# First version of the fused adjacency residual-norm kernel: raw engine programs with hand-placed semaphores, and one batch's tail interleaved into the next batch's symmetrisation

A Trainium2 kernel in raw Bass, reviewed for correctness before it was run.

## The reference

~~~python
import numpy as np
import jax
import jax.numpy as jnp
def _softmax(x, axis=-1):
    return jax.nn.softmax(x, axis=axis)
def _gelu(x):
    return jax.nn.gelu(x, approximate=True)
def _silu(x):
    return jax.nn.silu(x)
def _sigmoid(x):
    return jax.nn.sigmoid(x)
def _layernorm(x, axis=-1, eps=1e-05):
    m = jnp.mean(x, axis=axis, keepdims=True)
    v = jnp.var(x, axis=axis, keepdims=True)
    return (x - m) / jnp.sqrt(v + eps)
def _scatter_add(tgt, idx, src, axis=0):
    return tgt.at[idx].add(src)
def _segment_sum(src, seg, n):
    return jax.ops.segment_sum(src, seg, n)
kernel_name = 'mk_adj_resnorm_d1_adj_r2_4c9645'
def setup_inputs(seed: int=0):
    np.random.seed(seed)
    _w = jnp.asarray
    def _rec_inputs():
        import jax
        import jax.numpy as jnp
        _gk = jax.random.key(seed)
        x = -0.000929 + 1 * jax.random.normal(jax.random.fold_in(_gk, 1), (8, 2048, 64), jnp.float32)
        _w = (1.0 + jnp.arange(2048, dtype=jnp.float32)) ** (-0.5)
        _w = _w / _w.mean()
        _pij = jnp.clip(0.0078125 * _w[:, None] * _w[None, :], 0.0, 1.0)
        _a = jax.random.uniform(jax.random.fold_in(_gk, 2), (8, 2048, 2048)) < _pij
        _a = jnp.logical_or(_a, jnp.eye(2048, dtype=bool))
        _af = _a.astype(jnp.float32)
        _af = _af * jax.random.uniform(jax.random.fold_in(_gk, 3), (8, 2048, 2048), jnp.float32, 0.05, 1)
        adj = _af
        return (x, adj)
    x, adj = _rec_inputs()
    def _L0_gnn_setup():
        import jax, jax.numpy as jnp
        import numpy as np
        B, N, C, R = (4, 2048, 64, 16)
        EPS = 1e-12
        key = jax.random.key(seed)
        k_x, k_w, k_u = jax.random.split(key, 3)
        x = jax.random.normal(k_x, (B, N, C), dtype=jnp.float32)
        W = jax.random.uniform(k_w, (B, N, N), dtype=jnp.float32)
        U = 0.01 * jax.random.normal(k_u, (N, R), dtype=jnp.float32)
        w_scale = jnp.asarray(1.0, dtype=jnp.float32)
        return {'x': x, 'W': W, 'U': U, 'w_scale': w_scale}
    _L0_gnn_all = _L0_gnn_setup()
    _L0_gnn_in = {k: v for k, v in _L0_gnn_all.items() if k in ('U', 'w_scale')}
    del _L0_gnn_all
    return {'x': x, 'adj': adj, 'L0_gnn_U': _L0_gnn_in['U'], 'L0_gnn_w_scale': _L0_gnn_in['w_scale']}
def reference(x, adj, L0_gnn_U, L0_gnn_w_scale):
    import jax
    import jax.numpy as jnp
    def _L0_gnn_ref(x, W, U, w_scale):
        import jax, jax.numpy as jnp
        import numpy as np
        B, N, C, R = (4, 2048, 64, 16)
        EPS = 1e-12
        Ws = 0.5 * (W + jnp.swapaxes(W, -1, -2))
        A = jax.nn.sigmoid(U @ U.T)
        K = Ws * A[None, :, :]
        deg = jnp.maximum(K.sum(axis=-1), EPS)
        d = jax.lax.rsqrt(deg)
        K = K * d[:, :, None] * d[:, None, :]
        return w_scale * jnp.einsum('bnm,bmc->bnc', K, x)
    x = _layernorm(x + _L0_gnn_ref(x, adj, L0_gnn_U, L0_gnn_w_scale), axis=-1)
    return x
_drawn_inputs = setup_inputs
def setup_inputs(seed=0):
    import zlib
    import numpy as np
    out = dict(_drawn_inputs(seed))
    spreads = {}
    factors = {'L0_gnn_U': 64.0}
    for name, (base, spread) in spreads.items():
        noise = np.random.default_rng([zlib.crc32(name.encode()), seed]).standard_normal(out[name].shape)
        drawn = base * np.exp(spread * noise) if base else spread * noise
        out[name] = jnp.asarray(drawn.astype(out[name].dtype))
    for name, factor in factors.items():
        out[name] = (out[name] * factor).astype(out[name].dtype)
    return out
~~~

## The kernel

A first version; none has passed the check yet.

The kernel keeps one batch's whole 2048×2048 adjacency matrix in SBUF. It symmetrises the upper blocks with PE transposes, multiplies by a sigmoid gate computed once, and mirrors the result into the lower blocks while row sums give the degrees. The products K·Z, the turn back to node layout, the residual add and the layer norm of batch b-1 are spread through the fills and mirrors of batch b, so that PE, ACT, DVE, Pool and the DMA queue stay busy. Placement constants such as `COPY_AFTER_MIRROR` and `TURN_AFTER_FILL` set where each piece of the older batch's tail runs in each engine's program.

~~~python
import concourse.bass as bass
from concourse import mybir
from contextlib import ExitStack
def adjacency_resnorm_kernel(nc: bass.Bass, x: bass.AP, adj: bass.AP, U: bass.AP, w_scale: bass.AP, out: bass.AP):
    f32 = mybir.dt.float32
    ALU = mybir.AluOpType
    ACT = mybir.ActivationFunctionType
    AX = mybir.AxisListType
    P = 128
    B, N, C = x.shape
    R = U.shape[1]
    T = N // P
    W = 4
    NS = T // W
    CH = W * P
    EPS_DEG = 1e-12
    EPS_LN = 1e-5
    UNITS = [(I, S) for S in range(NS) for I in range(S + 1)]
    SUPERS = [sb for I, S in UNITS for sb in ([(I, S), (S, I)] if I < S else [(S, S)])]
    FILLS = [(u, W * I + g, max(W * I + g, W * S), W * (S + 1) - max(W * I + g, W * S))
             for u, (I, S) in enumerate(UNITS) for g in range(W)]
    MIRRORS = [(u, W * S + g, W * I, W if I < S else g, I if I < S else NS)
               for u, (I, S) in enumerate(UNITS) for g in range(W) if I < S or g]
    NF, NM, NSB, NU = len(FILLS), len(MIRRORS), len(SUPERS), len(UNITS)
    def joins_before(m):
        u, j, _, n, slot = MIRRORS[m]
        return W * u + (n if slot == NS else W)
    MIRRORS_AFTER = [[] for _ in range(NF)]
    for m, (u, j, _, _, _) in enumerate(MIRRORS):
        MIRRORS_AFTER[min(W * (u + 1) + j % W, NF - 1)].append(m)
    EARLY, MIDDLE = 4, 9
    PAIRS_BEFORE = [[] for _ in range(NF + 1)]
    for k in range(NSB):
        for h in range(2):
            if k < EARLY:
                at = 0
            elif k < MIDDLE:
                at = 1 + (2 * (k - EARLY) + h) * 11 // (2 * (MIDDLE - EARLY))
            else:
                at = 12 + (2 * (k - MIDDLE) + h) * 12 // (2 * (NSB - MIDDLE))
            PAIRS_BEFORE[at].append((k, h))
    COPY_AFTER_MIRROR, TURN_AFTER_FILL, HALF_AFTER_MIRROR = 20, 26, 23
    SCALE_AFTER_JOIN, MEAN_AFTER_JOIN, SQUARES_AFTER_JOIN, RSTD_AFTER_JOIN = 28, 31, 35, 37
    ROOT_AFTER_MIRROR = 32
    a_at = [P * sum(T - r for r in range(i)) for i in range(T)]
    ctx = ExitStack()
    with ctx:
        def sb(name, shape):
            return ctx.enter_context(nc.sbuf_tensor(name, shape, f32))
        def sem(name):
            return ctx.enter_context(nc.semaphore(name))
        K = sb("K", [P, T, N])
        A = sb("A", [P, P * T * (T + 1) // 2])
        X = sb("X", [P, T, C])
        Z = sb("Z", [P, T, C])
        YT = sb("YT", [P, N])
        H = sb("H", [P, T, C])
        UT = YT
        U4 = K[:, T - 1, :].rearrange("p (t q r) -> p t q r", t=T, q=4)
        SQ = YT[:, 0:T * C].rearrange("p (t c) -> p t c", c=C)
        ident = sb("ident", [P, P])
        u_in = sb("u_in", [P, T, R])
        deg_parts = sb("deg_parts", [P, T, NS + 1])
        deg = sb("deg", [P, T])
        deg_c = sb("deg_c", [P, T])
        deg_root = sb("deg_root", [P, T])
        dinv = sb("dinv", [P, T])
        ws = sb("ws", [P, 1])
        ws_half = sb("ws_half", [P, 1])
        s_out = sb("s_out", [P, T])
        total = sb("total", [P, T])
        mean = sb("mean", [P, T])
        sq_sum = sb("sq_sum", [P, T])
        std = sb("std", [P, T])
        rstd = sb("rstd", [P, T])
        eps_ln = sb("eps_ln", [P, 1])
        Y = ctx.enter_context(nc.psum_tensor("Y", [P, NS, CH], f32))
        FB = ctx.enter_context(nc.psum_tensor("FB", [P, 2, CH], f32))
        MB = ctx.enter_context(nc.psum_tensor("MB", [P, 2, CH], f32))
        YN = Y[:, :, :].rearrange("p s (t c) -> p (s t) c", c=P)
        w_loaded = [sem(f"w_loaded{u}") for u in range(NU)]
        x_loaded = sem("x_loaded")
        u_loaded = sem("u_loaded")
        ws_loaded = sem("ws_loaded")
        const_made = sem("const_made")
        u4_made = sem("u4_made")
        ut_turned = sem("ut_turned")
        ut_made = sem("ut_made")
        logits_made = sem("logits_made")
        a_made = sem("a_made")
        fill_done = sem("fill_done")
        add_done = sem("add_done")
        join_done = sem("join_done")
        mirror_done = sem("mirror_done")
        copy_done = sem("copy_done")
        deg_step = sem("deg_step")
        root_done = sem("root_done")
        ws_made = sem("ws_made")
        z_ready = sem("z_ready")
        s_ready = sem("s_ready")
        super_done = sem("super_done")
        yt_copied = sem("yt_copied")
        y_turned = sem("y_turned")
        half_copied = sem("half_copied")
        h_step = sem("h_step")
        hp_step = sem("hp_step")
        std_done = sem("std_done")
        h_free = sem("h_free")
        DEG_STEPS, H_STEPS, HP_STEPS, CONSTS = 3, 6, 4, 5
        x_v = x.rearrange("b (t p) c -> b p t c", p=P)
        out_v = out.rearrange("b (t p) c -> b p t c", p=P)
        adj_v = adj.rearrange("b (t p) m -> b p t m", p=P)
        def by_node(v, t0=0, t1=T):
            return v[:, t0:t1].unsqueeze(2).broadcast_to([P, t1 - t0, C])
        block = ctx.enter_context(nc.Block())
        @block.sync
        def _(sp):
            sp.dma_start(u_in[:, :, :], U.rearrange("(t p) r -> p t r", p=P)).then_inc(u_loaded, 16)
            def loads(b, first):
                for k, (r, c) in enumerate(SUPERS):
                    if not first:
                        sp.wait_ge(super_done, (b - 1) * NSB + k + 1)
                    elif r == NS - 1 and c == 0:
                        sp.wait_ge(ut_turned, NS)
                    u = UNITS.index((min(r, c), max(r, c)))
                    sp.dma_start(K[:, W * r:W * (r + 1), CH * c:CH * (c + 1)],
                                 adj_v[b, :, W * r:W * (r + 1), CH * c:CH * (c + 1)]).then_inc(w_loaded[u], 16)
                if not first:
                    sp.wait_ge(hp_step, (b - 1) * HP_STEPS + 1)
                sp.dma_start(X[:, :, :], x_v[b]).then_inc(x_loaded, 16)
            def store(b):
                sp.wait_ge(hp_step, b * HP_STEPS + 4)
                sp.dma_start(out_v[b], H[:, :, :]).then_inc(h_free, 16)
            loads(0, True)
            sp.dma_start(ws[:, :], w_scale.broadcast_to([P, 1])).then_inc(ws_loaded, 16)
            with sp.Fori(1, B) as b:
                loads(b, False)
                store(b - 1)
            store(B - 1)
            sp.wait_ge(h_free, 16 * (B + 1))
        @block.gpsimd
        def _(pool):
            pool.memset(ident[:, :], 0.0).then_inc(const_made, 1)
            pool.memset(K[:, T - 1, :], 0.0).then_inc(const_made, 1)
            pool.memset(deg_parts[:, :, :], 0.0).then_inc(const_made, 1)
            pool.memset(eps_ln[:, :], EPS_LN).then_inc(const_made, 1)
            pool.wait_ge(const_made, 4)
            pool.affine_select(out=ident[:, :], in_=ident[:, :], compare_op=ALU.not_equal, fill=1.0, base=0,
                               pattern=[[-1, P]], channel_multiplier=1).then_inc(const_made, 1)
            pool.memset(H[:, :, :], 0.0).then_inc(h_free, 16)
            with pool.Fori(0, B) as b:
                pool.wait_ge(h_step, b * H_STEPS + 2)
                pool.wait_ge(x_loaded, b * 16 + 16)
                pool.tensor_tensor(H[:, :, :], H[:, :, :], X[:, :, :], ALU.add).then_inc(hp_step, 1)
                pool.wait_ge(h_step, b * H_STEPS + 4)
                pool.tensor_tensor(H[:, :, :], H[:, :, :], by_node(mean), ALU.subtract).then_inc(hp_step, 1)
                pool.wait_ge(hp_step, b * HP_STEPS + 2)
                pool.tensor_tensor(SQ, H[:, :, :], H[:, :, :], ALU.mult).then_inc(hp_step, 1)
                pool.wait_ge(h_step, b * H_STEPS + 6)
                pool.tensor_tensor(H[:, :, :], H[:, :, :], by_node(rstd), ALU.mult).then_inc(hp_step, 1)
        @block.scalar
        def _(act):
            for c in range(NS):
                act.wait_ge(ut_turned, c + 1)
                act.activation(UT[:, CH * c:CH * (c + 1)], Y[:, c, :], ACT.Copy).then_inc(ut_made, 1)
            def sigmoids(u):
                act.wait_ge(logits_made, u + 1)
                for g in range(W):
                    _, i, j0, n = FILLS[W * u + g]
                    at = a_at[i] + P * (j0 - i)
                    act.activation(A[:, at:at + P * n], Y[:, g, 0:P * n], ACT.Sigmoid).then_inc(a_made, 1)
            def copy_mirror(b, m):
                _, j, i0, n, part = MIRRORS[m]
                act.wait_ge(mirror_done, b * NM + m + 1)
                act.activation(K[:, j, P * i0:P * (i0 + n)], MB[:, m % 2, 0:P * n], ACT.Copy,
                               accum_out=deg_parts[:, j, part:part + 1]).then_inc(copy_done, 1)
            def copy_products(b):
                act.wait_ge(super_done, b * NSB + NSB)
                for c in range(NS):
                    act.activation(YT[:, CH * c:CH * (c + 1)], Y[:, c, :], ACT.Copy).then_inc(yt_copied, 1)
            def copy_half(b):
                act.wait_ge(y_turned, b + 1)
                act.wait_ge(h_free, b * 16 + 16)
                act.activation(H[:, :, :], YN[:, :, C:2 * C], ACT.Copy).then_inc(half_copied, 1)
            def deviation(b):
                act.wait_ge(h_step, b * H_STEPS + 5)
                act.activation(std[:, :], sq_sum[:, :], ACT.Sqrt, bias=eps_ln[:, 0:1],
                               scale=1.0 / C).then_inc(std_done, 1)
            def batch(b, first):
                if first:
                    sigmoids(0)
                    sigmoids(1)
                for m in range(NM):
                    if first and m % W == 0 and m // W + 2 < NU:
                        sigmoids(m // W + 2)
                    copy_mirror(b, m)
                    if not first and m == COPY_AFTER_MIRROR:
                        copy_products(b - 1)
                    if not first and m == HALF_AFTER_MIRROR:
                        copy_half(b - 1)
                    if not first and m == ROOT_AFTER_MIRROR:
                        deviation(b - 1)
                act.wait_ge(deg_step, b * DEG_STEPS + 2)
                act.activation(deg_root[:, :], deg_c[:, :], ACT.Sqrt).then_inc(root_done, 1)
            act.wait_ge(const_made, CONSTS)
            batch(0, True)
            with act.Fori(1, B) as b:
                batch(b, False)
            copy_products(B - 1)
            copy_half(B - 1)
            deviation(B - 1)
        @block.vector
        def _(dve):
            dve.wait_ge(u_loaded, 16)
            dve.wait_ge(const_made, CONSTS)
            for q in range(4):
                dve.tensor_copy(U4[:, :, q, 0:R], u_in[:, :, :]).then_inc(u4_made, 1)
            def add(b, n):
                _, i, j0, w = FILLS[n]
                row = K[:, i, P * j0:P * (j0 + w)]
                dve.wait_ge(fill_done, b * NF + n + 1)
                dve.tensor_tensor(row, FB[:, n % 2, 0:P * w], row, ALU.add).then_inc(add_done, 1)
            def join(b, n, first):
                u, i, j0, w = FILLS[n]
                row = K[:, i, P * j0:P * (j0 + w)]
                at = a_at[i] + P * (j0 - i)
                S = UNITS[u][1]
                if first:
                    dve.wait_ge(a_made, n + 1)
                dve.wait_ge(add_done, b * NF + n + 1)
                dve.tensor_tensor_reduce(out=row, in0=row, in1=A[:, at:at + P * w], scale=1.0, scalar=0.0,
                                         op0=ALU.mult, op1=ALU.add,
                                         accum_out=deg_parts[:, i, S:S + 1]).then_inc(join_done, 1)
            def scale_products(b):
                dve.wait_ge(half_copied, b + 1)
                dve.tensor_tensor(H[:, :, :], YN[:, :, 0:C], H[:, :, :], ALU.add).then_inc(h_step, 1)
                dve.wait_ge(h_step, b * H_STEPS + 1)
                dve.wait_ge(s_ready, b + 1)
                dve.tensor_tensor(H[:, :, :], H[:, :, :], by_node(s_out), ALU.mult).then_inc(h_step, 1)
            def means(b):
                dve.wait_ge(hp_step, b * HP_STEPS + 1)
                dve.tensor_reduce(total[:, :], H[:, :, :], AX.X, ALU.add).then_inc(h_step, 1)
                dve.wait_ge(h_step, b * H_STEPS + 3)
                dve.tensor_scalar(mean[:, :], total[:, :], 1.0 / C, None, ALU.mult).then_inc(h_step, 1)
            def square_sums(b):
                dve.wait_ge(hp_step, b * HP_STEPS + 3)
                dve.tensor_reduce(sq_sum[:, :], SQ, AX.X, ALU.add).then_inc(h_step, 1)
            def inverse_deviation(b):
                dve.wait_ge(std_done, b + 1)
                dve.reciprocal(rstd[:, :], std[:, :]).then_inc(h_step, 1)
            def degrees(b):
                dve.wait_ge(copy_done, b * NM + NM)
                dve.wait_ge(join_done, b * NF + NF)
                dve.tensor_reduce(deg[:, :], deg_parts[:, :, :], AX.X, ALU.add).then_inc(deg_step, 1)
                dve.wait_ge(deg_step, b * DEG_STEPS + 1)
                dve.tensor_scalar(deg_c[:, :], deg[:, :], 0.5, EPS_DEG, ALU.mult, ALU.max).then_inc(deg_step, 1)
                dve.wait_ge(root_done, b + 1)
                dve.reciprocal(dinv[:, :], deg_root[:, :]).then_inc(deg_step, 1)
                dve.wait_ge(deg_step, b * DEG_STEPS + 3)
                dve.wait_ge(x_loaded, b * 16 + 16)
                for r in range(NS):
                    t0, t1 = W * r, W * (r + 1)
                    dve.tensor_tensor(Z[:, t0:t1, :], X[:, t0:t1, :], by_node(dinv, t0, t1),
                                      ALU.mult).then_inc(z_ready, 1)
                dve.tensor_scalar(s_out[:, :], dinv[:, :], ws_half[:, 0:1], None, ALU.mult).then_inc(s_ready, 1)
            def batch(b, first):
                add(b, 0)
                for n in range(NF):
                    if n + 1 < NF:
                        add(b, n + 1)
                    join(b, n, first)
                    if not first and n == SCALE_AFTER_JOIN:
                        scale_products(b - 1)
                    if not first and n == MEAN_AFTER_JOIN:
                        means(b - 1)
                    if not first and n == SQUARES_AFTER_JOIN:
                        square_sums(b - 1)
                    if not first and n == RSTD_AFTER_JOIN:
                        inverse_deviation(b - 1)
                if first:
                    dve.wait_ge(ws_loaded, 16)
                    dve.tensor_scalar(ws_half[:, :], ws[:, :], 0.5, None, ALU.mult).then_inc(ws_made, 1)
                    dve.wait_ge(ws_made, 1)
                degrees(b)
            batch(0, True)
            with dve.Fori(1, B) as b:
                batch(b, False)
            scale_products(B - 1)
            means(B - 1)
            square_sums(B - 1)
            inverse_deviation(B - 1)
        @block.tensor
        def _(pe):
            pe.wait_ge(const_made, CONSTS)
            pe.wait_ge(u4_made, 4)
            for t in range(T):
                last = pe.transpose(Y[:, t // W, P * (t % W):P * (t % W + 1)], K[:, T - 1, P * t:P * (t + 1)],
                                    ident[:, :])
                if t % W == W - 1:
                    last.then_inc(ut_turned, 1)
            def logits(u):
                if u == 0:
                    pe.wait_ge(ut_made, NS)
                else:
                    pe.wait_ge(a_made, W * u)
                for g in range(W):
                    _, i, j0, n = FILLS[W * u + g]
                    rows = slice(32 * g, 32 * g + R)
                    last = pe.matmul(Y[:, g, 0:P * n], UT[rows, P * i:P * (i + 1)], UT[rows, P * j0:P * (j0 + n)],
                                     start=True, stop=True)
                last.then_inc(logits_made, 1)
            def fill(b, n):
                u, i, j0, w = FILLS[n]
                I, S = UNITS[u]
                if n % W == 0:
                    pe.wait_ge(w_loaded[u], (b + 1) * (32 if I < S else 16))
                if n >= 2 or not isinstance(b, int):
                    pe.wait_ge(add_done, b * NF + n - 1)
                for k in range(w):
                    last = pe.transpose(FB[:, n % 2, P * k:P * (k + 1)], K[:, j0 + k, P * i:P * (i + 1)], ident[:, :])
                last.then_inc(fill_done, 1)
            def mirror(b, m):
                u, j, i0, w, part = MIRRORS[m]
                pe.wait_ge(join_done, b * NF + joins_before(m))
                if m >= 2 or not isinstance(b, int):
                    pe.wait_ge(copy_done, b * NM + m - 1)
                for k in range(w):
                    last = pe.transpose(MB[:, m % 2, P * k:P * (k + 1)], K[:, i0 + k, P * j:P * (j + 1)], ident[:, :])
                last.then_inc(mirror_done, 1)
            def product_pair(b, k, h):
                r, c = SUPERS[k]
                visits = [q for q, (_, cc) in enumerate(SUPERS) if cc == c]
                if h == 0:
                    pe.wait_ge(z_ready, b * NS + r + 1)
                for i in (W * r + 2 * h, W * r + 2 * h + 1):
                    half = slice(C * (i % 2), C * (i % 2) + C)
                    last = pe.matmul(Y[half, c, :], Z[:, i, :], K[:, i, CH * c:CH * (c + 1)],
                                     start=(k == visits[0] and h == 0), stop=(k == visits[-1] and h == 1))
                if h == 1:
                    last.then_inc(super_done, 1)
            def turn_products(b):
                for c in range(NS):
                    pe.wait_ge(yt_copied, b * NS + c + 1)
                    for t in range(W * c, W * (c + 1)):
                        last = pe.transpose(YN[:, t, :], YT[:, P * t:P * (t + 1)], ident[:, :])
                last.then_inc(y_turned, 1)
            def batch(b, first):
                for n in range(NF):
                    if not first:
                        for k, h in PAIRS_BEFORE[n]:
                            product_pair(b - 1, k, h)
                    if first and n % W == 0 and n // W + 1 < NU:
                        logits(n // W + 1)
                    fill(b, n)
                    for m in MIRRORS_AFTER[n]:
                        mirror(b, m)
                    if not first and n == TURN_AFTER_FILL:
                        turn_products(b - 1)
            logits(0)
            batch(0, True)
            with pe.Fori(1, B) as b:
                batch(b, False)
            for k in range(NSB):
                for h in range(2):
                    product_pair(B - 1, k, h)
            turn_products(B - 1)
_INS = ["x", "adj", "L0_gnn_U", "L0_gnn_w_scale"]
def kernel(**inputs):
    import numpy as _np
    import concourse.bacc as _bacc
    from concourse import mybir as _mybir
    from concourse.bass_utils import run_bass_kernel_spmd as _run
    nc = _bacc.Bacc("TRN2", target_bir_lowering=False, num_devices=1, dynamic_dma_scratch_size=1024)
    arrays, args = {}, []
    for name in _INS:
        a = _np.ascontiguousarray(inputs[name])
        if a.ndim == 0:
            a = a.reshape(1)
        arrays[f"in_{name}"] = a
        args.append(nc.dram_tensor(f"in_{name}", a.shape, _mybir.dt.from_np(a.dtype), kind="ExternalInput").ap())
    shape = tuple(inputs["x"].shape)
    args.append(nc.dram_tensor("out_0", shape, _mybir.dt.float32, kind="ExternalOutput").ap())
    adjacency_resnorm_kernel(nc, *args)
    r = _run(nc, [arrays], core_ids=[0])
    return r.results[0]["out_0"]
~~~

## The check

The check is the build for the chip, then a run in the instruction-level simulator with its race detector on. The run must end, and the outputs must be finite and agree with the reference within bounds. The ways it can end:

A. it passes
B. a data race: two accesses to the same memory (SBUF, PSUM or DRAM) that nothing orders, a PSUM bank conflict among them
C. a semaphore race: a wait that different increments can meet, or an increment or clear that is not ordered with a wait and can change what the wait sees
D. deadlock or hang: instructions wait on each other for ever, whether the build finds the cycle, the simulator stops, or the run times out
E. NaN or inf turns up in an output or on the way
F. wrong values: finite, but they differ from the reference by more than the check allows
G. a read of memory that was never written or still holds another tile's data, or an access out of bounds
H. the build refuses the kernel: no space, an operand or instruction that the hardware rules do not allow, or a check of the builder such as low-precision accumulation
I. the chip stops the program with an error

## The review, before the run

Sizes: T=16, W=4, NS=4, NU=10, NSB=16, NF=40, NM=36.

**Cross-engine order of the interleaved tail (least trusted).** Each engine runs its program in order, so every tail piece must be reachable on all engines.
- Mirrors per unit are 3,4,3,4,4,3,4,4,4,3, so unit 5, the diagonal (2,2), owns m=18, 19, 20.
- `MIRRORS_AFTER[min(W * (u + 1) + j % W, NF - 1)]` puts m=18 after fill 25, m=19 after fill 26 and m=20 after fill 27 (24+3).
- ACT runs `copy_products(b - 1)` only after `copy_mirror(b, 20)`. For b=1 that copy waits for `mirror_done` ≥ 36+20+1 = 57.
- PE runs `turn_products(b - 1)` right after fill 26 and its mirror 19. By then it has posted 36+20 = 56 mirrors.
- The first wait of the turn is `pe.wait_ge(yt_copied, b * NS + c + 1)`, which is `yt_copied` ≥ 1 for batch 0. Only `copy_products` increments `yt_copied`.
- PE therefore waits for ACT's copy, and ACT waits for mirror 20, which sits after the turn in PE's program. No other engine can post either semaphore. The cycle closes on the first trip of `Fori(1, B)`.

**Other placements, traced and free of cycles.**
- `copy_half` after mirror 23: that mirror follows fill 30, which needs add 28. DVE has issued add 29 before it blocks in `scale_products` after join 28.
- `deviation` after mirror 32: that mirror follows fill 39, which needs add 37. DVE has issued add 38 before it blocks after join 37.
- `PAIRS_BEFORE` finishes every super before the fill that needs its reload. For example k=9 and 10 end at n=14 and unit 6 starts at n=24.
- Batch 0 logits and sigmoids: `logits(u)` waits for `a_made` ≥ 4u. `sigmoids(9)` at m=28 needs logits issued at n=32 and copies up to m=27, whose mirror is at n=34. Batch 0 completes.

**Buffers.**
- FB: fill n waits for `add_done` of n-2. MB: mirror m waits for copy m-2. NF and NM are even, so parity holds across batches.
- K: reloads wait for `super_done` per super. Mirror copies wait for joins, which follow the adds and fills. The `U4` alias is guarded by `sp.wait_ge(ut_turned, NS)` before the first load touching row tile 15.
- Y: logits banks are freed by `a_made`. Products are held by `z_ready`, which DVE posts after copies and joins. Turns reuse a bank only after `yt_copied`.
- YT, UT and SQ: the next `copy_products` follows `deviation`, which waited for the DVE read of SQ.
- H: `h_free` counts the memset's 16 plus 16 per store, ending at 144 = 16·(B+1).
- X reload waits for the Pool add, which follows the DVE reads of X.
- `w_loaded[u]` waits for the full 32 or 16 per batch, so no partial DMA count can satisfy it.
- Same-engine dependent reads carry their own waits, for example `add_done` before each join.

**PSUM rules.** Y takes 4 banks, FB 2 and MB 2. Even and odd products use partitions 0–63 and 64–127, which are separate quadrants, so each half's `start` clears only its own bits, as the Trainium skill's "PSUM — Partial Sum Buffer" page describes. The four row-tiled logits matmuls go to different banks.

**Space.** K 128 KiB, A 68 KiB, X, Z and H 4 KiB each, YT 8 KiB and about 2.5 KiB of small tensors come to about 218.5 KiB. That fits 224 KiB with the scratch cut to 1024 bytes, though the margin is thin.

**Uninitialised reads and numerics.** `U4` is zeroed before the four copies, `deg_parts` slot 4 of the g=0 rows is zeroed, and UT is fully written. The 0.5 factor is applied in both `deg_c` and `ws_half`, matching the reference. Biased variance and eps are right.

The remaining doubt is whether the builder refuses something first, such as the SBUF total or an argument order.

A 2%, B 2%, C 1%, D 89%, E 0.5%, F 1%, G 0.5%, H 3.5%, I 0.5%.

Forecast: D.

## The result

The version deadlocked.

~~~text
DeadlockException: Deadlock detected!
simulate(): machine quiescent with 42 timeline(s) still parked — deadlock:
  core 0 I-2012: parked on DeviceAcquire { device: Engine { engine: PE, component: WAIT_STAGE }, role: OTHER, parts: DeviceParts { mask: 65535, mode: 0 } }
  core 0 I-2012: parked on SemWait { wait: SyncWait { sync_type: semaphore, id: 130, ant_name: Some("yt_copied"), wait_mode: sem_ge_reg, wait_value: None, wait_reg: Some("PE_tmp_1596") }, receive_overhead_ns: 29 }
  core 0 I-2013: parked on DeviceAcquire { device: Engine { engine: PE, component: WAIT_STAGE }, role: OTHER, parts: DeviceParts { mask: 65535, mode: 0 } }
  core 0 I-2014: parked on DeviceAcquire { device: Engine { engine: PE, component: WAIT_STAGE }, role: OTHER, parts: DeviceParts { mask: 65535, mode: 0 } }
  core 0 I-2015: parked on DeviceAcquire { device: Engine { engine: PE, component: WAIT_STAGE }, role: OTHER, parts: DeviceParts { mask: 65535, mode: 0 } }
  core 0 I-2017: parked on DeviceAcquire { device: Engine { engine: PE, component: WAIT_STAGE }, role: OTHER, parts: DeviceParts { mask: 65535, mode: 0 } }
  core 0 I-2018: parked on DeviceAcquire { device: Engine { engine: PE, component: WAIT_STAGE }, role: OTHER, parts: DeviceParts { mask: 65535, mode: 0 } }
  core 0 I-2019: parked on DeviceAcquire { device: Engine { engine: PE, component: WAIT_STAGE }, role: OTHER, parts: DeviceParts { mask: 65535, mode: 0 } }
  core 0 I-2020: parked on DeviceAcquire { device: Engine { engine: PE, component: WAIT_STAGE }, role: OTHER, parts: DeviceParts { mask: 65535, mode: 0 } }
  core 0 I-2378: park
~~~

## The repair

A later version passed the same check. Against the failing version:

~~~diff
--- before.py
+++ after.py
@@ -39,9 +39,9 @@
             else:
                 at = 12 + (2 * (k - MIDDLE) + h) * 12 // (2 * (NSB - MIDDLE))
             PAIRS_BEFORE[at].append((k, h))
-    COPY_AFTER_MIRROR, TURN_AFTER_FILL, HALF_AFTER_MIRROR = 20, 26, 23
-    SCALE_AFTER_JOIN, MEAN_AFTER_JOIN, SQUARES_AFTER_JOIN, RSTD_AFTER_JOIN = 28, 31, 35, 37
-    ROOT_AFTER_MIRROR = 32
+    COPY_AFTER_MIRROR, TURN_AFTER_FILL, HALF_AFTER_MIRROR = 17, 27, 20
+    SCALE_AFTER_JOIN, MEAN_AFTER_JOIN, SQUARES_AFTER_JOIN, RSTD_AFTER_JOIN = 28, 31, 35, 38
+    ROOT_AFTER_MIRROR = 31
     a_at = [P * sum(T - r for r in range(i)) for i in range(T)]
     ctx = ExitStack()
     with ctx:
~~~

## Why

**The lines at fault.** The constants `COPY_AFTER_MIRROR, TURN_AFTER_FILL, HALF_AFTER_MIRROR = 20, 26, 23` place two ends of one handshake in two engine programs. A third rule, `MIRRORS_AFTER[min(W * (u + 1) + j % W, NF - 1)].append(m)`, fixes where PE issues each mirror. The three do not agree.

**Where mirror 20 falls.** Units 0 to 5 own 3, 4, 3, 4, 4 and 3 mirrors, so unit 5 owns m = 18, 19 and 20, with `j % W` = 1, 2 and 3. PE issues these after fills 25, 26 and 27 (24 + 1, 24 + 2, 24 + 3).

**Code order on the two engines, first trip of `Fori(1, B)`, b = 1.**
- PE: fill 26, mirror 19, `turn_products(b - 1)`, fill 27, mirror 20.
- ACT: `copy_mirror(b, 19)`, `copy_mirror(b, 20)`, `copy_products(b - 1)`.

**Who waits for whom.**
- PE stands in `pe.wait_ge(yt_copied, b * NS + c + 1)`. For batch 0 and c = 0 it needs 1. Only `copy_products` increments `yt_copied`, and batch 0's copy lies after mirror 20 in ACT's program.
- ACT stands in `act.wait_ge(mirror_done, b * NM + m + 1)` and needs 36 + 20 + 1 = 57. PE has posted 36 + 20 = 56. The 57th increment lies after the turn in PE's program.

Neither engine can pass, and nothing else increments either semaphore. By the same trace the others then run dry. DVE waits in add 27 for fill 27, Pool waits for `h_step`, and SP waits for `hp_step` before reloading X.

**The tool message.** It shows PE instruction I-2012 parked on `yt_copied`, with later PE instructions queued behind it. The wait is `sem_ge_reg` on `PE_tmp_1596`, which fits the loop body, where `b` is a runtime value. The printed text breaks off before any line that names ACT, and it gives no wait value. ACT's half of the cycle and the trip number are counted from the code.

**The repair.** `COPY_AFTER_MIRROR` goes from 20 to 17, and mirror 17 is issued after fill 23. `TURN_AFTER_FILL` goes from 26 to 27, so the turn now follows mirror 20. ACT's copy also needs all of batch 0's supers. The last pair sits at 12 + 13·12//14 = 23, ahead of fill 23, so that wait is met too. This cures the order and hides nothing.

By the trace either change alone breaks the cycle: copy at 14 to 19 with the turn left at 26, or turn at 27 with the copy left at 20 (both not run). Below 14 another cycle would close: ACT would wait in `copy_products` for the last super, while PE, before the last pair at n = 23, would wait at a mirror of fill 22 or earlier for a mirror copy that lies behind it in ACT's program. Together they give PE four fills between the mirror that releases the copy and the turn that needs it.

**Lines with nothing to do with this cycle.** `HALF_AFTER_MIRROR` 23 to 20, `RSTD_AFTER_JOIN` 37 to 38 and `ROOT_AFTER_MIRROR` 32 to 31 move other handshakes. Their old values trace free of cycles. They look like retiming, but no run separates them from the two changes that matter.

## On a chip

It would hang on a chip too: PE and ACT each run their own instruction stream and wait for increments that lie behind the other's wait. This rests on the code and on the Trainium skill's "Debugging Trainium Hangs" page, which gives an unsatisfiable set of semaphore waits as a cause of kernel hangs; no chip run is shown.

## The review in hindsight

The review was right, and named the semaphore that the tool reported. The deciding step was to turn the placement constants into positions in each engine's program. It numbered unit 5's mirrors as 18, 19 and 20, and put m = 20 after fill 27. It then compared 56 mirrors posted with 57 needed, at a turn placed after fill 26.

Checking each semaphore by itself would not have shown the fault. The totals of `yt_copied` and `mirror_done` balance over the whole kernel, and only the order is wrong.

It also traced the `copy_half` and `deviation` placements and called them free of cycles. Recounting agrees, but no run shows those old values beside a repaired copy and turn. No real flaw is visible.

## What to carry to other kernels

When work of one batch is slotted into another batch's instruction streams by position constants, list each engine's program around the slot and compare the posts made so far with the value awaited. Balanced totals do not rule out a deadlock.

A slot numbered in one unit, such as mirrors, and a slot numbered in another, such as fills, must be put on one scale first. Check the producer's slot and the consumer's slot as a pair: whatever the producer waits for, directly or through other engines, from the engine that blocks in the consumer's wait must come before that wait in that engine's program.
